# Start-up of the attention kernel: padded DRAM pitch for the q/k parts, reordered first-batch stores, loads and value jobs, and new PE filler matmuls

A Trainium2 kernel in raw Bass, reviewed for correctness before it was run.

## The reference

~~~python
import numpy as np
import jax
import jax.numpy as jnp
def _softmax(x, axis=-1):
    return jax.nn.softmax(x, axis=axis)
def _gelu(x):
    return jax.nn.gelu(x, approximate=True)
def _silu(x):
    return jax.nn.silu(x)
def _sigmoid(x):
    return jax.nn.sigmoid(x)
def _layernorm(x, axis=-1, eps=1e-05):
    m = jnp.mean(x, axis=axis, keepdims=True)
    v = jnp.var(x, axis=axis, keepdims=True)
    return (x - m) / jnp.sqrt(v + eps)
def _scatter_add(tgt, idx, src, axis=0):
    return tgt.at[idx].add(src)
def _segment_sum(src, seg, n):
    return jax.ops.segment_sum(src, seg, n)
kernel_name = 'mk_seq_postln_d1_jaxref_r4_2717a1'
def setup_inputs(seed: int=0):
    np.random.seed(seed)
    _w = jnp.asarray
    def _L0_attn_setup():
        import jax, jax.numpy as jnp
        import numpy as np
        HIDDEN = 256
        HEADS = 16
        HEAD_DIM = HIDDEN // HEADS
        ROPE_BASE = 10000.0
        def _rope_cos_sin(seq_len, dim):
            inv_freq = 1.0 / ROPE_BASE ** (jnp.arange(0, dim, 2, dtype=jnp.float32) / dim)
            t = jnp.arange(seq_len, dtype=jnp.float32)
            freqs = jnp.einsum('i,j->ij', t, inv_freq)
            emb = jnp.concatenate([freqs, freqs], axis=-1)
            return (jnp.cos(emb), jnp.sin(emb))
        def _apply_rope(x, cos, sin):
            x1, x2 = (x[..., 0::2], x[..., 1::2])
            c = cos[..., :x1.shape[-1]]
            s = sin[..., :x1.shape[-1]]
            return jnp.concatenate([x1 * c - x2 * s, x1 * s + x2 * c], axis=-1)
        key = jax.random.key(seed)
        ks = jax.random.split(key, 9)
        B, S = (4, 512)
        lim = 1.0 / np.sqrt(HIDDEN)
        def lin(kw, kb):
            W = jax.random.uniform(kw, (HIDDEN, HIDDEN), jnp.float32, -lim, lim)
            b = jax.random.uniform(kb, (HIDDEN,), jnp.float32, -lim, lim)
            return (W, b)
        Wq, bq = lin(ks[0], ks[1])
        Wk, bk = lin(ks[2], ks[3])
        Wv, bv = lin(ks[4], ks[5])
        Wo, bo = lin(ks[6], ks[7])
        x = jax.random.normal(ks[8], (B, S, HIDDEN), jnp.float32)
        return {'x': x, 'Wq': Wq, 'bq': bq, 'Wk': Wk, 'bk': bk, 'Wv': Wv, 'bv': bv, 'Wo': Wo, 'bo': bo}
    _L0_attn_in = _L0_attn_setup()
    def _L0_ffn_setup():
        import jax, jax.numpy as jnp
        import numpy as np
        EPS = 1e-05
        def _quantize(W):
            gamma = jnp.mean(jnp.abs(W))
            return jnp.clip(jnp.round(W / (gamma + EPS)), -1.0, 1.0)
        key = jax.random.key(seed)
        k_x, k_w1, k_b1, k_w2, k_b2 = jax.random.split(key, 5)
        n_embd = 256
        d_ff = 4 * n_embd
        B, S = (4, 1024)
        bound1 = 1.0 / np.sqrt(n_embd)
        bound2 = 1.0 / np.sqrt(d_ff)
        x = jax.random.normal(k_x, (B, S, n_embd), dtype=jnp.float32)
        W1 = jax.random.uniform(k_w1, (d_ff, n_embd), jnp.float32, -bound1, bound1)
        b1 = jax.random.uniform(k_b1, (d_ff,), jnp.float32, -bound1, bound1)
        W2 = jax.random.uniform(k_w2, (n_embd, d_ff), jnp.float32, -bound2, bound2)
        b2 = jax.random.uniform(k_b2, (n_embd,), jnp.float32, -bound2, bound2)
        return {'x': x, 'W1': W1, 'b1': b1, 'W2': W2, 'b2': b2}
    _L0_ffn_in = _L0_ffn_setup()
    _d = {'L0_attn_x': _L0_attn_in['x'], 'L0_attn_Wq': _L0_attn_in['Wq'], 'L0_attn_bq': _L0_attn_in['bq'], 'L0_attn_Wk': _L0_attn_in['Wk'], 'L0_attn_bk': _L0_attn_in['bk'], 'L0_attn_Wv': _L0_attn_in['Wv'], 'L0_attn_bv': _L0_attn_in['bv'], 'L0_attn_Wo': _L0_attn_in['Wo'], 'L0_attn_bo': _L0_attn_in['bo'], 'L0_ffn_W1': _L0_ffn_in['W1'], 'L0_ffn_b1': _L0_ffn_in['b1'], 'L0_ffn_W2': _L0_ffn_in['W2'], 'L0_ffn_b2': _L0_ffn_in['b2']}
    _x0 = _d['L0_attn_x']
    _d['L0_attn_x'] = jax.random.normal(jax.random.fold_in(jax.random.key(seed), 1), (16, 1024, 256), dtype=_x0.dtype)
    del _x0
    return _d
def reference(L0_attn_x, L0_attn_Wq, L0_attn_bq, L0_attn_Wk, L0_attn_bk, L0_attn_Wv, L0_attn_bv, L0_attn_Wo, L0_attn_bo, L0_ffn_W1, L0_ffn_b1, L0_ffn_W2, L0_ffn_b2):
    def _L0_attn_ref(x, Wq, bq, Wk, bk, Wv, bv, Wo, bo):
        import jax, jax.numpy as jnp
        import numpy as np
        HIDDEN = 256
        HEADS = 16
        HEAD_DIM = HIDDEN // HEADS
        ROPE_BASE = 10000.0
        def _rope_cos_sin(seq_len, dim):
            inv_freq = 1.0 / ROPE_BASE ** (jnp.arange(0, dim, 2, dtype=jnp.float32) / dim)
            t = jnp.arange(seq_len, dtype=jnp.float32)
            freqs = jnp.einsum('i,j->ij', t, inv_freq)
            emb = jnp.concatenate([freqs, freqs], axis=-1)
            return (jnp.cos(emb), jnp.sin(emb))
        def _apply_rope(x, cos, sin):
            x1, x2 = (x[..., 0::2], x[..., 1::2])
            c = cos[..., :x1.shape[-1]]
            s = sin[..., :x1.shape[-1]]
            return jnp.concatenate([x1 * c - x2 * s, x1 * s + x2 * c], axis=-1)
        B, S, _ = x.shape
        scale = HEAD_DIM ** (-0.5)
        def proj(W, b):
            y = jnp.einsum('bsd,ed->bse', x, W) + b
            return y.reshape(B, S, HEADS, HEAD_DIM).transpose(0, 2, 1, 3)
        q = proj(Wq, bq)
        k = proj(Wk, bk)
        v = proj(Wv, bv)
        cos, sin = _rope_cos_sin(S, HEAD_DIM)
        cos = cos[None, None]
        sin = sin[None, None]
        q = _apply_rope(q, cos, sin) * scale
        k = _apply_rope(k, cos, sin)
        attn = jnp.einsum('bhsd,bhtd->bhst', q, k)
        attn = jax.nn.softmax(attn, axis=-1)
        out = jnp.einsum('bhst,bhtd->bhsd', attn, v)
        out = out.transpose(0, 2, 1, 3).reshape(B, S, HIDDEN)
        return jnp.einsum('bsd,ed->bse', out, Wo) + bo
    def _L0_ffn_ref(x, W1, b1, W2, b2):
        import jax, jax.numpy as jnp
        import numpy as np
        EPS = 1e-05
        def _quantize(W):
            gamma = jnp.mean(jnp.abs(W))
            return jnp.clip(jnp.round(W / (gamma + EPS)), -1.0, 1.0)
        Wq1 = _quantize(W1)
        Wq2 = _quantize(W2)
        h = jax.nn.relu(jnp.einsum('bsd,fd->bsf', x, Wq1) + b1)
        out = jnp.einsum('bsf,df->bsd', h, Wq2) + b2
        return out
    x = L0_attn_x
    x = _layernorm(x + _L0_attn_ref(x, L0_attn_Wq, L0_attn_bq, L0_attn_Wk, L0_attn_bk, L0_attn_Wv, L0_attn_bv, L0_attn_Wo, L0_attn_bo), axis=-1)
    x = _layernorm(x + _L0_ffn_ref(x, L0_ffn_W1, L0_ffn_b1, L0_ffn_W2, L0_ffn_b2), axis=-1)
    return x
_drawn_inputs = setup_inputs
def setup_inputs(seed=0):
    import zlib
    import numpy as np
    out = dict(_drawn_inputs(seed))
    spreads = {}
    factors = {'L0_attn_Wq': 8.0,
     'L0_attn_bq': 8.0,
     'L0_attn_Wk': 8.0,
     'L0_attn_bk': 8.0,
     'L0_attn_Wv': 4.871,
     'L0_ffn_b1': 21.642,
     'L0_ffn_b2': 64.0,
     'L0_attn_bv': 4.683,
     'L0_attn_bo': 2.807}
    for name, (base, spread) in spreads.items():
        noise = np.random.default_rng([zlib.crc32(name.encode()), seed]).standard_normal(out[name].shape)
        drawn = base * np.exp(spread * noise) if base else spread * noise
        out[name] = jnp.asarray(drawn.astype(out[name].dtype))
    for name, factor in factors.items():
        out[name] = (out[name] * factor).astype(out[name].dtype)
    return out
~~~

## The kernel before

This version passed the check below.

Parts that the change does not touch are left out, as marked.

~~~python
import numpy as np
import concourse.bass as bass
from concourse import mybir
from contextlib import ExitStack
B, S, D = 16, 1024, 256
H, HD = 16, 16
F = 1024
P = 128
G = 4
HG = H // G
TQ = S // G
TL = TQ // P
TT = S // P
KC = D // P
FT = F // P
QH = 2
NQ = S // QH
STEPS = QH * TT
VW = HD + 1
PARTS = 2
TERMS = 3
ROWS = TERMS * HD
MROWS = 2
UPPER = P // 2
RING = 3
SC_BANKS = 2
MS_BANKS = 3
HALF = HG // 2
Q_PARTS = [0, 0, 1]
K_PARTS = [0, 1, 0]
EPS = 1e-5
Q_SCALE = HD ** -0.5
NS1 = HG * TT * 2
OWN_STEPS = 4
HALF_TILES = NS1 // QH
IN_WAIT = 12
TERNARY_PIECES = 4
JOBS_BEHIND = ("e0", "o0", "v0", "t3a", "f0", "f2", "g0", "g2")
PROJ_JOBS = {1: [{2: "e0", 3: "e1", 4: "o0", 5: "o1", 6: "v0", 7: "v1"}],
             2: [{0: "e0", 1: "e1", 2: "o0", 3: "o1", 4: "v0", 5: "v1"}, {8: "e0", 9: "e1", 10: "o0", 11: "o1", 12: "v0", 13: "v1"}]}
TAIL_JOBS = {0: "t3a", 1: "t3b", 6: "t4", 8: "f0", 9: "f1", 10: "f2", 11: "f3", 12: "g0", 13: "g1", 14: "g2", 15: "g3"}
SPLIT_STEP = 14
SPARE_WEIGH = 3
FILL_AT_START = 12
FILL_FROM = 20
FILL_COLUMNS = (192, 320, 256)
FILL_AT_END = 5
SECOND_SPLIT_STEP = 5
RECIP_AT = (10, 3)
FIRST_RECIP_AT = (11, 3)
HEADS_SIDE_BY_SIDE = (0, 2, 1, 3)
LOW_STEPS = {61: 0, 62: 1}
FIRST_NORM = {(1, 1): "sum 0", (1, 2): "sum 1", (1, 3): "stats 0", (3, 2): "stats 1", (3, 3): "moments 0"}
SECOND_SUMS = {(15, 1): "sum 0", (15, 2): "sum 1"}
LAST_PERIOD = 11
LAST_JOBS = {0: "t3a", 1: "t3b", 6: "t4", 7: "f0", 8: "f1", 9: "f2", 10: "f3", 13: "g0", 14: "g1", 15: "g2", 16: "g3"}
LAST_FIRST_NORM = {(1, 1): "sum 0", (1, 2): "sum 1", (2, 1): "stats 0", (2, 3): "stats 1", (3, 0): "moments 0"}
LAST_SECOND_NORM = {(16, 1): "sum 0", (16, 2): "sum 1", (17, 1): "stats 0", (17, 3): "stats 1", (18, 0): "moments 0"}
LAST_RECIP_AT = (3, 3)
LAST_LOW_AT = (6, 2)
SECOND_NORM = {(6, 1): "stats 0", (8, 1): "stats 1", (8, 3): "moments 0"}
NORM_BEFORE_LAST = {(0, 1): "stats 0", (0, 3): "stats 1", (2, 0): "moments 0"}
MAXIMA_AT = {(OWN_STEPS, 0): "combine 1", (OWN_STEPS, 1): "turn 1",
             (OWN_STEPS + TT, 0): "combine 0", (OWN_STEPS + TT, 1): "turn 0"}
def projected(b, g):
# ... lines 66 to 115 left out
FIRST_TILES = in_first_unit()
FIRST_ORDER = [*range(0, HALF_TILES, 2), *range(1, HALF_TILES, 2)]
def maxima_of(b, g, part):
# ... lines 119 to 122 left out
    return kind, b + (g + ahead) // G, (g + ahead) % G, qh
def tile_of(n):
    k, upper = n // 4, n % 4 < 2
    return HALF * upper + k // (TT // 2) % HALF, k // TT * (TT // 2) + k % (TT // 2), n % 2
def operands_of(b, g, n):
    j, qt, kh = tile_of(n)
    unit, half = half_at(b, g, qt // (TT // QH))
    return unit, j, half * (TT // QH) + qt % (TT // QH), kh
def wait_used(engine, semaphore, count):
    if count > 0:
        engine.wait_ge(semaphore, count)
def build(nc, x, xt, wqk, bqk, wv, bvc, wo, bo, w1, b1, w2, b2, rope, ident, out):
    fp32 = mybir.dt.float32
    bf16 = mybir.dt.bfloat16
    fp32r = mybir.dt.float32r
    ALU = mybir.AluOpType
    ACT = mybir.ActivationFunctionType
    AX = mybir.AxisListType
    qk_d = nc.dram_tensor("qk_parts", (B, 2, D, PARTS, S), fp32).ap()
    v_d = nc.dram_tensor("v_ones", (B, G, P, TT * HG * VW), fp32).ap()
    at_d = nc.dram_tensor("attention", (B, G, P, S), fp32).ap()
    rd_d = nc.dram_tensor("reciprocals", (B, G, H, TQ), fp32).ap()
    m_d = nc.dram_tensor("maxima", (B, G, QH, MROWS, HG * S), fp32).ap()
    with ExitStack() as ctx:
        def sb(name, shape, dt=fp32):
            return ctx.enter_context(nc.sbuf_tensor(name, shape, dt))
        def pb(name, shape):
            return ctx.enter_context(nc.psum_tensor(name, shape, fp32))
        def sem(name):
            return ctx.enter_context(nc.semaphore(name))
        id_sb = sb("id_sb", [P, P])
        ones = sb("ones", [P, P])
        wqk_r = [sb(f"wqk_r{i}", [P, KC, 2, 2, P], fp32r) for i in range(2)]
        bqk_sb = sb("bqk_sb", [P, 2, 2])
        wv_r = [sb(f"wv_r{i}", [P, KC, D], fp32r) for i in range(2)]
        wo_sb = sb("wo_sb", [P, KC, D])
        wo_r = [sb(f"wo_r{i}", [P, KC, D], fp32r) for i in range(2)]
# ... lines 160 to 177 left out
        rot = sb("rot", [P, 2, 2, TQ])
        parts = sb("parts", [P, 2, 2, PARTS, TQ], fp32r)
        v_st = sb("v_st", [P, G, TL, HG, VW])
        qa = [sb(f"qa{i}", [P, HALF, S], fp32r) for i in range(RING + 1)]
        ka = [sb(f"ka{i}", [P, HALF, S], fp32r) for i in range(RING + 1)]
        v_sb = [sb(f"v_sb{i}", [P, TT, HG, VW]) for i in range(2)]
        prob = [sb(f"prob{i}", [P, HG, NQ]) for i in range(2)]
# ... lines 185 to 272 left out
        QK_DMAS = 2 * 2 * TERMS
# ... lines 274 to 312 left out
        def parts_stored_before(b, g):
            return upto(b, g, 32, 0) - 32 * G
        def operand(ring, b, g, j, rows):
            base = j // HALF * UPPER
            return ring[slot_of(b, g)][base:base + rows, j % HALF, :]
# ... lines 318 to 370 left out
        def _(sp):
# ... lines 372 to 375 left out
            def v_out(b, g):
                sp.wait_ge(s["v_taken"], upto(b, g, 2, 2))
                sp.dma_start(v_d[b].rearrange("g p n -> p g n")[:, :, g * TL * HG * VW:(g + 1) * TL * HG * VW],
                             (v_st if b else first_values[g])[:, :, :, :, :].rearrange("p g t h c -> p g (t h c)")).then_inc(s["v_stored"], 16)
            def parts_out(b, g):
                sp.wait_ge(s["parts_done"], upto(b, g, 1, 1))
# ... lines 382 to 386 left out
            def first_heads_out(g):
                sp.wait_ge(s["parts_done"], g + 1)
                first_parts_out(g, 0, P // G)
            def first_parts_out(g, begin, end):
                for i in range(2):
                    sp.dma_start(qk_d[0, i].rearrange("(p e) a t -> p e a t", e=2)[begin:end, :, :, g * TQ:(g + 1) * TQ],
# ... lines 393 to 399 left out
            def load_qk(b, g):
                if g == 0:
                    sp.wait_ge(s["v_stored"], upto(b, G, 16, 0))
                    sp.wait_ge(s["parts_stored"], parts_stored_before(b, G))
                wait_used(sp, s["s2_ready"], upto(b, g, HG * STEPS, (1 - RING) * HG * STEPS))
                load_rows(b, g, slice(0, S), qk_loaded[slot_of(b, g)])
            def load_v(b, g, qh=0):
                i = values_of(b, g, qh)
                sp.dma_start(v_sb[i][:, :, :, :].rearrange("p t h c -> p (t h c)"), v_d[b, half_at(b, g, qh)[0]]
                             ).then_inc(v_loaded[i], 16)
            def move_maxima(b, g, qh):
                sp.wait_ge(s["mx_taken"], upto(b, g, QH, qh + 1))
                for m in range(MROWS):
# ... lines 413 to 462 left out
            def unit(b, g, tail, first, tail_before):
# ... lines 464 to 489 left out
                for at in proj[-1:]:
                    proj_out(*at)
            def batch(b, tail=True, first=False, tail_before=True):
                for g in range(G):
                    unit(b, g, tail, first, tail_before)
# ... lines 495 to 533 left out
            def last_batch():
                b = B - 1
                for st_ in range(G * STEPS):
# ... lines 537 to 554 left out
                    if st_ % TT == 5 and st_ < (G * QH - 1) * TT:
                        after = QH * g + qh + 1
                        move_maxima(b, after // QH, after % QH)
                    if st_ == 6:
                        sp.wait_ge(s["s2_ready"], upto(b, 0, HG * STEPS, 0))
# ... lines 560 to 580 left out
            sp.dma_start(cs_sb[:, :, TQ:S], rope[:, :, 1, TQ:S]).then_inc(s["rope_loaded"], 16)
            sp.dma_start(prob[0][:, :, :].rearrange("p h q -> p (h q)").rearrange("p (c f) -> p c f", c=KC),
                         w1.rearrange("(c p) f -> p c f", p=P)).then_inc(s["w1_loaded"], 16)
            sp.dma_start(prob[1][:, :, :].rearrange("p h q -> p (h q)").rearrange("p (c f) -> p c f", c=FT),
                         w2.rearrange("(c p) f -> p c f", p=P)).then_inc(s["w2_loaded"], 16)
            sp.dma_start(id_sb[:, :], ident).then_inc(s["consts_loaded"], 16)
            sp.dma_start(wo_sb[:, :, :], wo.rearrange("(c p) f -> p c f", p=P)).then_inc(s["consts_loaded"], 16)
            sp.dma_start(bo_sb[:, :], bo.partition_broadcast(P)).then_inc(s["consts_loaded"], 16)
            sp.dma_start(b2_sb[:, :], b2.partition_broadcast(P)).then_inc(s["consts_loaded"], 16)
            sp.dma_start(b1_sb[:, :], b1).then_inc(s["consts_loaded"], 16)
            sp.dma_start(bvc_sb[:, :], bvc).then_inc(s["consts_loaded"], 16)
            v_out(0, 0)
            parts_out(0, 0)
            first_heads_out(1)
            sp.wait_ge(s["rows_set"], 2)
            for at in range(2):
                sp.wait_ge(first_stored[at], 32)
            load_side(sp, 1, 0, 0, slice(0, NQ), s["first_rows"])
            first_heads_out(2)
            first_parts_out(1, P // G, P)
            first_heads_out(3)
            sp.wait_ge(s["v_stored"], 16)
            v_out(0, 1)
            for at in range(2, G):
                sp.wait_ge(first_stored[at], 32)
            load_side(sp, 1, 0, 0, slice(NQ, S), qk_loaded[0])
            v_out(0, 2)
            for at in range(2, G):
                first_parts_out(at, P // G, P)
            v_out(0, 3)
            proj_in(1, 0)
            for at in range(1, G):
                sp.wait_ge(first_stored[at], 64)
            sp.wait_ge(s["v_stored"], 16 * G)
            load_v(0, 0)
            sp.wait_ge(s["rows_set"], 2 * RING + 2)
            load_qk(0, 1)
            move_maxima(0, 0, 0)
            sp.wait_ge(s["bias_ready"], 1)
            for piece in range(TERNARY_PIECES):
                columns = slice(piece % 2 * (F // 2), (piece % 2 + 1) * (F // 2))
                sp.dma_start(raw_again[piece], w1[piece // 2 * P:(piece // 2 + 1) * P, columns]).then_inc(s["w1_again"], 16)
            for piece in range(TERNARY_PIECES):
                sp.dma_start(raw_again[TERNARY_PIECES + piece].rearrange("p (c f) -> p c f", c=2),
                             w2.rearrange("(c p) f -> p c f", p=P)[:, 2 * piece:2 * piece + 2, :]).then_inc(s["w2_again"], 16)
            sp.wait_ge(s["abs_summed"], 2)
            batch(0, tail=False, first=True, tail_before=False)
            batch(1, tail_before=False)
            for b in range(2, B - 2):
                batch(b)
            batch(B - 2)
            last_batch()
            sp.wait_ge(s["out_stored"], 16 * B * G)
        @block.tensor
        def _(pe):
            halves = [0]
            turned = [0]
            begun = {}
            def in_halves(banks, terms, phase, first=True, last=True, tell=None):
                if phase == 1 and first:
                    if tell:
# ... lines 642 to 644 left out
                for n, pair in enumerate(terms):
                    for half in range(2):
                        out_ = half ^ phase
                        stationary, moving = pair[out_]
                        rows = slice(half * UPPER, (half + 1) * UPPER)
                        done = nc.tensor.matmul(banks[out_], stationary[rows], moving[rows],
                                                start=(first and phase == 0 and n == 0),
                                                stop=(last and phase == 1 and n == len(terms) - 1))
# ... lines 653 to 658 left out
                return done
            def proj_job(b, g, kind, phase, bank_free, x_parts=xt_r, banks=job):
                if phase == 0 and kind == "e":
                    pe.wait_ge(s["xt_low"], upto(b, g, 1, 1))
# ... lines 663 to 666 left out
                for c in range(KC):
                    for wp, xp in ((0, 0), (1, 0), (0, 1)):
                        if kind == "v":
                            terms.append([(x_parts[xp][:, c, i * P:(i + 1) * P], wv_r[wp][:, c, :]) for i in range(2)])
                        else:
                            terms.append([(wqk_r[wp][:, c, i, "eo".index(kind), :], x_parts[xp][:, c, :]) for i in range(2)])
                columns = slice(TQ, 2 * TQ) if kind == "v" else slice(0, TQ)
                last = in_halves([bank[:, columns] for bank in banks[0:2]], terms, phase,
                                 tell=("v_half", upto(b, g, 1, 1)) if kind == "v" else None)
                full = {"e": "even", "o": "odd", "v": "v"}[kind]
# ... lines 677 to 680 left out
            def tail_job(b, g, name, phase, bank_free):
                banks = [bank[:, 0:TQ] for bank in job]
                if phase == 0:
                    if name[0:2] == "t3" and name != "t3b":
# ... lines 685 to 690 left out
                if name == "t4":
                    if phase == 1:
                        return bank_free
                    for n in range(KC * TL):
                        for half in range(2):
                            rows = slice(half * UPPER, (half + 1) * UPPER)
                            last = nc.tensor.transpose(banks[half][:, n * UPPER:(n + 1) * UPPER],
                                                       h1[rows, n % TL, n // TL * P:(n // TL + 1) * P], id_sb[rows, rows])
                    last.then_inc(s["t4_ready"], 1)
                    return [("split_low", upto(b, g, 1, 1))] if b >= B - 2 else [("t4_taken", upto(b, g, 2, 2))]
                if name[0:2] == "t3":
                    terms = [[((att_t, ar)[ap][:, c, tl * P:(tl + 1) * P], wo_r[wp][:, c, :]) for tl in range(TL)]
                             for c in range(KC) for wp, ap in ((0, 0), (1, 0), (0, 1))]
                    last = in_halves(banks, terms, phase)
                if phase == 0:
# ... lines 706 to 822 left out
            def late_second(g, part, phase):
# ... lines 824 to 833 left out
                terms = [[(hid_r_of[g][low][:, f, (half ^ phase) * P:((half ^ phase) + 1) * P], w2_sb[:, f, :]) for half in range(2)]
                         for f in hidden for low in range(2)]
                cross([pair], [bank[:, 0:TQ] for bank in pairs_of[pair]], terms, phase, (0, 1) if first else (), last, "t6_ready" if last else None)
            def whole(job_, *args):
                for phase in range(2):
                    free = job_(*args[:3], phase, *args[3:])
                return free
            def maximum(tiles):
                for b, g, at, n in tiles:
# ... lines 843 to 845 left out
                    wait_used(pe, s["s1_taken"], maxima_before(upto(b, g, NS1, at)))
                    nc.tensor.matmul(maximum_bank(upto(b, g, NS1, at))[:, :], operand(qa, b, unit_, j, ROWS)[:, qt * P:(qt + 1) * P],
                                     operand(ka, b, unit_, j, ROWS)[:, kh * 512:(kh + 1) * 512], start=True, stop=True
                                     ).then_inc(s["s1_ready"], 1)
            def scores(b, g, st_, j, tiles):
# ... lines 851 to 858 left out
                head = head_at(b, g, st_, j)
                nc.tensor.matmul(score_bank(upto(b, g, HG * STEPS, n))[:, :], operand(ka, b, unit_, head, ROWS + MROWS)[:, tt * P:(tt + 1) * P],
                                 operand(qa, b, unit_, head, ROWS + MROWS)[:, half * NQ:(half + 1) * NQ], start=True, stop=True
                                 ).then_inc(s["s2_ready"], 1)
                maximum(tiles)
            def weigh(b, g, st_, begin=0, end=NQ):
# ... lines 865 to 874 left out
                for j in range(HG):
                    last = nc.tensor.matmul(ob[32 * j:32 * j + VW, begin:end], v_sb[values][:, tt, j, :], prob[st_ % 2][:, j, begin:end],
                                            start=(tt == 0 and begin == 0), stop=(tt == TT - 1 and end == NQ))
                if end == NQ:
# ... lines 879 to 884 left out
            def run(job_, free):
                stage, at, name = job_
                if stage == "proj":
                    return proj_job(*at, name[0], int(name[1]), free)
                if name[0] == "g":
                    part = int(name[1])
# ... lines 891 to 893 left out
                return tail_job(*at, name, int(name == "t3b"), free)
            def batch(b, tail=True, last=False, first=False):
                free = [("bias_folded", 1), ("thr_half", 1)] + ([("ternary_done", 2 * TERNARY_PIECES)] if b else []) + ([("t6_taken", upto(b, 0, TL, -G * TL))] if tail else [])
                spare = False
                for g in range(G):
# ... lines 899 to 903 left out
                        if spare:
                            for what, n in () if after_spare else free:
                                wait_used(pe, s[what], n)
                            at_end = maximum_tiles(b, g, 4 * st_ + 3, last)[-1]
                            free = [("exp_done", upto(b, g, HG * STEPS, HG * (st_ + 1))),
                                    ("s1_taken", upto(at_end[0], at_end[1], NS1, at_end[2] + 1))]
                        for j in range(HG):
                            scores(b, g, st_, j, tiles[j])
                            if j == (3 if behind else 1):
                                for job_ in jobs:
                                    free = run(job_, free)
                            if j == 3 and last and g * STEPS + st_ in LOW_STEPS:
                                low_output(2, LOW_STEPS[g * STEPS + st_])
                            if (jobs or spare) and j == (SPARE_WEIGH if spare else 1 if behind else 3):
                                weigh_before(b, g, st_, first, 0, NQ)
                            elif not jobs and not spare and j % 2 == 1:
                                weigh_before(b, g, st_, first, j // 2 * (NQ // 2), (j // 2 + 1) * (NQ // 2))
                return free
            def fill(columns):
                nc.tensor.matmul(job[0][:, 0:columns], operand(qa, 0, 0, 0, ROWS)[:, 0:P], operand(ka, 0, 0, 0, ROWS)[:, 0:columns], start=True, stop=True)
            pe.wait_ge(s["ones_set"], 1)
            for n in range(FILL_AT_START):
                nc.tensor.matmul(job[0][:, 0:P], ones[:, :], ones[:, :], start=True, stop=True)
            frees = {"e": [], "o": [], "v": []}
            order = [(g, kind) for g in range(G) for kind in "eo"]
            for g, kind in order[0:4] + [(0, "v")] + order[4:] + [(g, "v") for g in range(1, G)]:
                pe.wait_ge(s["weights_low"], 1 + "eov".index(kind))
                free = frees["e"] if (g, kind) == (2, "v") else [("v_taken", 4)] if (g, kind) == (3, "v") else frees[kind]
                frees[kind] = whole(proj_job, 0, g, kind, free, first_r[g], first_value_banks[g] if kind == "v" else first_banks[kind])
            for name in ("even_taken", "odd_taken"):
                pe.wait_ge(s[name], 2 * G)
            pe.wait_ge(s["first_rows"], 16 * QK_DMAS)
            for i, n in enumerate(FIRST_ORDER):
                if i == SC_BANKS:
                    pe.wait_ge(s["v_taken"], 2 * G)
                if i == HALF_TILES // 2:
                    pe.wait_ge(qk_loaded[0], loads_of(0, 0))
                if i == HALF_TILES // 2 + len(free_banks):
                    pe.wait_ge(s["abs_summed"], 2)
                    nc.tensor.matmul(job[1][:, TQ:TQ + 2], ones[:, :], asum[:, :], start=True, stop=True).then_inc(s["sums_ready"], 1)
                    pe.wait_ge(s["consts_loaded"], 96)
                    pe.wait_ge(s["bias_spread"], KC)
                    for c in range(KC):
                        last = nc.tensor.matmul(job[1][:, 0:D], y2[:, c, 0:P], wo_sb[:, c, :], start=(c == 0), stop=(c == KC - 1))
                    last.then_inc(s["bias_ready"], 1)
                wait_used(pe, s["s1_taken"], i + 1 - len(free_banks))
                j, qt, kh = tile_of(n)
                nc.tensor.matmul(free_banks[i % len(free_banks)][:, :], operand(qa, 0, 0, j, ROWS)[:, qt * P:(qt + 1) * P],
                                 operand(ka, 0, 0, j, ROWS)[:, kh * 512:(kh + 1) * 512], start=True, stop=True
                                 ).then_inc(s["s1_ready"], 1)
                if i >= FILL_FROM:
                    fill(FILL_COLUMNS[0])
            pe.wait_ge(s["s1_taken"], HALF_TILES)
            pe.wait_ge(s["rows_set"], 2 * RING)
            for n in range(HALF_TILES, HALF_TILES + IN_WAIT):
                maximum([(0, 0, n, n)])
                fill(FILL_COLUMNS[1])
            for n in range(FILL_AT_END):
                fill(FILL_COLUMNS[2])
            batch(0, tail=False, first=True)
            batch(1)
            for b in range(2, B - 2):
                batch(b)
            batch(B - 2)
            frees = batch(B - 1, last=True)
            end = B - 1
            weigh(end, G - 1, STEPS - 1)
            frees = run(("tail", (end, 1), "f2"), frees)
            turn_denominators()
            mid_output(1)
            spread_reciprocals()
            frees = run(("tail", (end, 1), "f3"), frees)
            high_output(2, 1)
            mid_output(0)
            high_output(2, 0, last=True)
            low_output(3, 0)
            high_output(3, 0)
            frees = run(("tail", (end, 1), "g0"), frees)
            low_output(3, 1)
            high_output(3, 1, last=True)
            frees = run(("tail", (end, 1), "g1"), frees)
            turn_norm(2)
# ... lines 986 to 1013 left out
        def _(act):
            def finish(job_):
                stage, at, name = job_
                {"proj": proj_job, "tail": tail_job}[stage](*at, name)
            def exps(b, g, st_, j):
                n = 4 * st_ + j
# ... lines 1020 to 1040 left out
            def split_x(b, g):
                act.wait_ge(s["xt_loaded"], upto(b, g, 16, 16) - G * 16)
                wait_used(act, s["v_ready"], upto(b, g, 1, 0))
                nc.scalar.activation(xt_r[0][:, :, :], xt_sb[:, :, :], ACT.Copy).then_inc(s["xt_high"], 1)
            def proj_job(b, g, name, tiles=(0,), banks=job):
                if name == "v1":
                    act.wait_ge(s["v_ready"], upto(b, g, 1, 1))
                    into = v_st if b else first_values[g]
                    if b or g == G - 1:
                        act.wait_ge(s["v_stored"], upto(b, g, 16, 0) if b else 16)
                    for tl in tiles:
                        done = nc.scalar.activation(
# ... lines 1053 to 1069 left out
            def tail_job(b, g, name):
                if name == "t4" and b >= B - 2:
                    take_turned(b, g, [bank[:, 0:TQ] for bank in job], h1_t[0])
                elif name == "t4":
                    act.wait_ge(s["t4_ready"], upto(b, g, 1, 1))
# ... lines 1075 to 1087 left out
            def take_last_hidden(g, n):
                bank = pairs_of[first_layer_at[g, n]][0][:, 0:TQ]
                act.wait_ge(s["f_ready"], upto(B - 1, g, FT // 2, n + 1))
                nc.scalar.activation(hid_r_of[g][0][:, 2 * n, :], bank, ACT.Relu, bias=b1_sb[:, 2 * n:2 * n + 1])
                act.wait_ge(s["hid_low"], upto(B - 1, 2, FT // 2, n + 1 if g == G - 1 else 0))
                nc.scalar.activation(hid_of[n][:, 0, :], bank, ACT.Relu, bias=b1_sb[:, 2 * n:2 * n + 1]
                                     ).then_inc(s["f_even_taken"], 1)
            def finish_rest(job_):
                stage, at, name = job_
                if name in ("f1", "f3"):
                    take_hidden(*at, int(name[1]), job[0][:, TQ:2 * TQ])
            def batch(b, tail=True, first=False):
                for g in range(G):
                    for st_ in range(STEPS):
# ... lines 1102 to 1135 left out
            nc.scalar.activation(bqk_sb[:, 0, :], bqk_sb[:, 0, :], ACT.Copy, scale=Q_SCALE).then_inc(s["bias_scaled"], 1)
            split_first(1)
            act.wait_ge(s["ones_set"], 1)
            act.wait_ge(s["bias_scaled"], 1)
            proj_job(0, 0, "e1", (0, 1), first_banks["e"])
            act.wait_ge(s["values_loaded"], 16)
            nc.scalar.activation(wv_r[0][:, :, :].rearrange("p c f -> p (c f)"), wv_raw, ACT.Copy).then_inc(s["weights_high"], 1)
            split_first(2)
            proj_job(0, 0, "o1", (0, 1), first_banks["o"])
            split_first(3)
            proj_job(0, 1, "e1", (0, 1), first_banks["e"])
            proj_job(0, 1, "o1", (0, 1), first_banks["o"])
            round_first(0)
            proj_job(0, 0, "v1", (0, 1), first_value_banks[0])
            for g in (2, 3):
                proj_job(0, g, "e1", (0, 1), first_banks["e"])
                proj_job(0, g, "o1", (0, 1), first_banks["o"])
                round_first(g - 1)
            for at in range(2):
                act.wait_ge(first_stored[at], 32)
            load_side(act, 0, 0, 0, slice(0, NQ), s["first_rows"])
            proj_job(0, 1, "v1", (0, 1), first_value_banks[1])
            round_first(G - 1)
            proj_job(0, 2, "v1", (0, 1), first_value_banks[2])
            proj_job(0, 3, "v1", (0, 1), first_value_banks[3])
            def sum_absolutes(n):
                act.wait_ge(s[("w1_loaded", "w2_loaded")[n]], 16)
                wait_used(act, s["abs_summed"], n)
                nc.scalar.activation(scratch, prob[n][:, :, :].rearrange("p h q -> p (h q)"),
                                     ACT.Abs, accum_out=asum[:, n:n + 1]).then_inc(s["abs_summed"], 1)
            sum_absolutes(0)
            for at in range(2, G):
                act.wait_ge(first_stored[at], 32)
            load_side(act, 0, 0, 0, slice(NQ, S), qk_loaded[0])
            sum_absolutes(1)
            split_x(1, 0)
            act.wait_ge(s["consts_loaded"], 96)
            batch(0, tail=False, first=True)
            batch(1)
            for b in range(2, B - 2):
                batch(b)
            batch(B - 2)
# ... lines 1178 to 1187 left out
        def _(dve):
            def maximum(tiles):
                for b, g, at, n in tiles:
                    j, qt, kh = tile_of(n)
                    if at % HALF_TILES == 0:
                        wait_used(dve, s["max_done"], upto(b, g, QH, at // HALF_TILES + 1 - 2 * QH))
# ... lines 1194 to 1217 left out
            def take_key_half(b, g, name):
                if name == "v1":
                    dve.wait_ge(s["v_ready"], upto(b, g, 1, 1))
                    wait_used(dve, s["v_stored"], upto(b, g, 16, 0))
                    nc.vector.tensor_copy(v_st[:, :, 1, :, 0:HD], job[1][:, TQ:TQ + D].rearrange("p (g h c) -> p g h c", g=G, h=HG)
                                          ).then_inc(s["v_taken"], 1)
# ... lines 1224 to 1328 left out
            def last_batch():
                b = B - 1
                for st_ in range(G * STEPS):
                    g = st_ // STEPS
                    for part in range(4):
# ... lines 1334 to 1341 left out
                        for k, r in last_tails_at(st_):
                            if (r, part) == LAST_RECIP_AT and k <= G:
                                invert(*last_tail(k + 1))
                            if (r, part) == LAST_LOW_AT:
                                take_turned_low(*last_tail(k), [bank[:, 0:TQ] for bank in job], h1_t)
                        if (st_, part) == (51, 3):
                            dve.wait_ge(s["low_den_loaded"], 16)
# ... lines 1349 to 1352 left out
                        for stage, at, name in last_jobs(st_):
                            if name in ("f1", "f3") and part in (1, 2):
                                p = part - 1
                                take_hidden(*at, int(name[1]) - 1 + p, job[1][:, p * TQ:(p + 1) * TQ])
            def batch(b, tail=True, tail_before=True):
                for g in range(G):
                    before = b - 1 + (g - 1) // G, (g - 1) % G
# ... lines 1360 to 1384 left out
            def split_first(g):
                dve.wait_ge(s["xt_high"], g + 1)
                nc.vector.tensor_tensor(first_r[g][1][:, :, :], first_x[g][:, :, :], first_r[g][0][:, :, :], ALU.subtract
                                        ).then_inc(s["xt_low"], 1)
            def first_low(g):
                out_ = first_parts[g]
                for e in range(2):
# ... lines 1392 to 1396 left out
            def first_maxima(begin, end):
                for i in range(begin, end):
                    j, qt, kh = tile_of(FIRST_ORDER[i])
                    dve.wait_ge(s["s1_ready"], i + 1)
                    nc.vector.reduce_max(mxp[0][:, kh, j * TT + qt:j * TT + qt + 1], free_banks[i % len(free_banks)][:, :], AX.X).then_inc(s["s1_taken"], 1)
# ... lines 1402 to 1404 left out
            for e in range(2):
                dve.wait_ge(s["weights_high"], e + 1)
                nc.vector.tensor_tensor(wqk_r[1][:, :, :, e, :], wqk_raw.rearrange("p (c i e m) -> p e c i m", c=KC, i=2, e=2)[:, e],
                                        wqk_r[0][:, :, :, e, :], ALU.subtract).then_inc(s["weights_low"], 1)
            dve.wait_ge(s["ones_set"], 1)
            dve.wait_ge(s["weights_low"], 2)
            dve.wait_ge(s["first_rope"], 16)
            for g in range(G):
                if g == 1:
                    dve.wait_ge(s["rope_loaded"], 16)
                rotate_even(dve, nc.vector, 0, g, first_rot[g])
                if g == 0:
                    dve.wait_ge(s["weights_high"], 3)
                    nc.vector.tensor_tensor(wv_r[1][:, :, :].rearrange("p c f -> p (c f)"), wv_raw, wv_r[0][:, :, :].rearrange("p c f -> p (c f)"),
                                            ALU.subtract).then_inc(s["weights_low"], 1)
                    dve.wait_ge(s["xt_low"], 2)
                    split_first(2)
                    dve.wait_ge(s["weights_low"], 3)
                rotate_odd(dve, nc.vector, 0, g)
                if g == 0:
                    split_first(3)
                if g > 0:
                    first_low(g - 1)
                add_first(g)
            first_low(G - 1)
            first_maxima(0, HALF_TILES // 2)
            dve.wait_ge(s["consts_loaded"], 96)
            for c in range(KC):
                nc.vector.tensor_scalar(y2[:, c, 0:P], ones[:, :], bvc_sb[:, c:c + 1], None, ALU.mult
                                        ).then_inc(s["bias_spread"], 1)
            first_maxima(HALF_TILES // 2, HALF_TILES)
            dve.wait_ge(s["mx_cleared"], 1)
            for kind in ("combine", "turn"):
                take_maxima(kind, 0, 0, 0)
            dve.wait_ge(s["abs_summed"], 2)
            dve.wait_ge(s["sums_ready"], 1)
            dve.wait_ge(s["bias_ready"], 1)
            nc.vector.tensor_scalar(thr[:, 1, :], job[1][:, TQ:TQ + 2], 1.0 / (D * F), EPS, ALU.mult, ALU.add
                                    ).then_inc(s["thr_half"], 1)
            dve.wait_ge(s["thr_half"], 1)
            nc.vector.tensor_scalar(thr[:, 0, :], thr[:, 1, :], 0.5, None, ALU.mult).then_inc(s["thr_half"], 1)
            dve.wait_ge(s["thr_half"], 2)
            nc.vector.tensor_scalar(thr[:, 1, :], thr[:, 0, :], -1.0, None, ALU.mult).then_inc(s["thresholds_set"], 1)
            nc.vector.tensor_tensor(bo_sb[:, :], job[1][:, 0:D], bo_sb[:, :], ALU.add).then_inc(s["bias_folded"], 1)
            maximum([(0, 0, n, n) for n in range(HALF_TILES, HALF_TILES + IN_WAIT)])
            batch(0, tail=False, tail_before=False)
# ... lines 1451 to 1459 left out
            for n in range(2):
                columns = slice(n * TQ, (n + 1) * TQ)
                nc.vector.tensor_tensor(high_heads[:, columns], sc[0][:, columns], at_st[1][:, columns], ALU.mult).then_inc(s["high_scaled"], 1)
            for p in range(2):
                take_hidden(B - 1, 1, 2 + p, job[1][:, p * TQ:(p + 1) * TQ])
# ... lines 1465 to 1495 left out
        def _(pool):
# ... lines 1497 to 1650 left out
            def unit(b, g, tail, tail_before):
# ... lines 1652 to 1702 left out
                if prepared(b, g)[0] >= 0:
                    normalise(*prepared(b, g))
            def batch(b, tail=True, tail_before=True):
                for g in range(G):
                    unit(b, g, tail, tail_before)
# ... lines 1708 to 1711 left out
            for i in range(2 * RING + 2):
# ... lines 1713 to 1716 left out
                base = i % 2 * UPPER
                nc.gpsimd.memset(ka[i // 2][base + ROWS - HD:base + UPPER, :, :].bitcast(fp32), 1.0).then_inc(s["rows_set"], 1)
                pool.wait_ge(s["rows_set"], i + 1)
            split_x(1, 0)
# ... lines 1721 to 1725 left out
            split_output_weights()
            pool.wait_ge(s["bias_folded"], 1)
            batch(0, tail=False, tail_before=False)
            batch(1, tail_before=False)
# ... lines 1730 to 1747 left out
def rope_table():
# ... lines 1749 to 1754 left out
    return np.ascontiguousarray(np.tile(table, (H, 1, 1, 1)).astype(np.float32))
def kernel(**inputs):
# ... lines 1757 to 1782 left out
    args = [nc.dram_tensor(n, v.shape, mybir.dt.from_np(v.dtype), kind="ExternalInput").ap() for n, v in arrays.items()]
    args.append(nc.dram_tensor("out", (B, S, D), mybir.dt.float32, kind="ExternalOutput").ap())
# ... lines 1785 to 1788 left out
~~~

## The change

The change shortens the start-up before the steady batches. It pads each row of `qk_d` by `P` elements so that row strides are no longer a large power of two. It also reorders the first stores, loads, value evacuations and low-part subtractions so that each is issued nearer to when its input is ready. The filler matmuls that keep the PE clock up now run on the row half that the current maximum tile leaves idle, with 512 and 192 columns per tile. A final series fills both halves side by side, one job bank each, after the bias has been read out.

~~~diff
--- before.py
+++ after.py
@@ -19,8 +19,9 @@
 VW = HD + 1
 PARTS = 2
 TERMS = 3
 ROWS = TERMS * HD
+PITCH = S + P
 MROWS = 2
 UPPER = P // 2
 RING = 3
 SC_BANKS = 2
@@ -40,12 +41,12 @@
              2: [{0: "e0", 1: "e1", 2: "o0", 3: "o1", 4: "v0", 5: "v1"}, {8: "e0", 9: "e1", 10: "o0", 11: "o1", 12: "v0", 13: "v1"}]}
 TAIL_JOBS = {0: "t3a", 1: "t3b", 6: "t4", 8: "f0", 9: "f1", 10: "f2", 11: "f3", 12: "g0", 13: "g1", 14: "g2", 15: "g3"}
 SPLIT_STEP = 14
 SPARE_WEIGH = 3
-FILL_AT_START = 12
-FILL_FROM = 20
-FILL_COLUMNS = (192, 320, 256)
-FILL_AT_END = 5
+FILL_AT_START = 17
+FILL_FROM = 16
+FILL_COLUMNS = (512, 192)
+FILL_AT_END = 10
 SECOND_SPLIT_STEP = 5
 RECIP_AT = (10, 3)
 FIRST_RECIP_AT = (11, 3)
 HEADS_SIDE_BY_SIDE = (0, 2, 1, 3)
@@ -137,9 +138,9 @@
     fp32r = mybir.dt.float32r
     ALU = mybir.AluOpType
     ACT = mybir.ActivationFunctionType
     AX = mybir.AxisListType
-    qk_d = nc.dram_tensor("qk_parts", (B, 2, D, PARTS, S), fp32).ap()
+    qk_d = nc.dram_tensor("qk_parts", (B, 2, D, PARTS, PITCH), fp32).ap()
     v_d = nc.dram_tensor("v_ones", (B, G, P, TT * HG * VW), fp32).ap()
     at_d = nc.dram_tensor("attention", (B, G, P, S), fp32).ap()
     rd_d = nc.dram_tensor("reciprocals", (B, G, H, TQ), fp32).ap()
     m_d = nc.dram_tensor("maxima", (B, G, QH, MROWS, HG * S), fp32).ap()
@@ -595,28 +596,27 @@
             sp.wait_ge(s["rows_set"], 2)
             for at in range(2):
                 sp.wait_ge(first_stored[at], 32)
             load_side(sp, 1, 0, 0, slice(0, NQ), s["first_rows"])
+            sp.wait_ge(s["v_stored"], 16)
             first_heads_out(2)
-            first_parts_out(1, P // G, P)
             first_heads_out(3)
-            sp.wait_ge(s["v_stored"], 16)
             v_out(0, 1)
             for at in range(2, G):
                 sp.wait_ge(first_stored[at], 32)
             load_side(sp, 1, 0, 0, slice(NQ, S), qk_loaded[0])
+            for at in range(1, G):
+                first_parts_out(at, P // G, P)
             v_out(0, 2)
-            for at in range(2, G):
-                first_parts_out(at, P // G, P)
             v_out(0, 3)
             proj_in(1, 0)
             for at in range(1, G):
                 sp.wait_ge(first_stored[at], 64)
             sp.wait_ge(s["v_stored"], 16 * G)
             load_v(0, 0)
+            move_maxima(0, 0, 0)
             sp.wait_ge(s["rows_set"], 2 * RING + 2)
             load_qk(0, 1)
-            move_maxima(0, 0, 0)
             sp.wait_ge(s["bias_ready"], 1)
             for piece in range(TERNARY_PIECES):
                 columns = slice(piece % 2 * (F // 2), (piece % 2 + 1) * (F // 2))
                 sp.dma_start(raw_again[piece], w1[piece // 2 * P:(piece // 2 + 1) * P, columns]).then_inc(s["w1_again"], 16)
@@ -918,10 +918,13 @@
                                 weigh_before(b, g, st_, first, 0, NQ)
                             elif not jobs and not spare and j % 2 == 1:
                                 weigh_before(b, g, st_, first, j // 2 * (NQ // 2), (j // 2 + 1) * (NQ // 2))
                 return free
-            def fill(columns):
-                nc.tensor.matmul(job[0][:, 0:columns], operand(qa, 0, 0, 0, ROWS)[:, 0:P], operand(ka, 0, 0, 0, ROWS)[:, 0:columns], start=True, stop=True)
+            def fill(j, columns, bank=job[0]):
+                nc.tensor.matmul(bank[:, 0:columns], operand(qa, 0, 0, j, ROWS)[:, 0:P], operand(ka, 0, 0, j, ROWS)[:, 0:columns], start=True, stop=True)
+            def fill_other_half(n):
+                for columns in FILL_COLUMNS:
+                    fill((tile_of(n)[0] + HALF) % HG, columns)
             pe.wait_ge(s["ones_set"], 1)
             for n in range(FILL_AT_START):
                 nc.tensor.matmul(job[0][:, 0:P], ones[:, :], ones[:, :], start=True, stop=True)
             frees = {"e": [], "o": [], "v": []}
@@ -951,16 +954,18 @@
                 nc.tensor.matmul(free_banks[i % len(free_banks)][:, :], operand(qa, 0, 0, j, ROWS)[:, qt * P:(qt + 1) * P],
                                  operand(ka, 0, 0, j, ROWS)[:, kh * 512:(kh + 1) * 512], start=True, stop=True
                                  ).then_inc(s["s1_ready"], 1)
                 if i >= FILL_FROM:
-                    fill(FILL_COLUMNS[0])
+                    fill_other_half(n)
             pe.wait_ge(s["s1_taken"], HALF_TILES)
             pe.wait_ge(s["rows_set"], 2 * RING)
             for n in range(HALF_TILES, HALF_TILES + IN_WAIT):
                 maximum([(0, 0, n, n)])
-                fill(FILL_COLUMNS[1])
+                fill_other_half(n)
+            pe.wait_ge(s["bias_folded"], 1)
             for n in range(FILL_AT_END):
-                fill(FILL_COLUMNS[2])
+                for half in range(2):
+                    fill(half * HALF, TQ, job[half])
             batch(0, tail=False, first=True)
             batch(1)
             for b in range(2, B - 2):
                 batch(b)
@@ -1150,14 +1155,14 @@
             for g in (2, 3):
                 proj_job(0, g, "e1", (0, 1), first_banks["e"])
                 proj_job(0, g, "o1", (0, 1), first_banks["o"])
                 round_first(g - 1)
+            for g in (1, 2):
+                proj_job(0, g, "v1", (0, 1), first_value_banks[g])
             for at in range(2):
                 act.wait_ge(first_stored[at], 32)
             load_side(act, 0, 0, 0, slice(0, NQ), s["first_rows"])
-            proj_job(0, 1, "v1", (0, 1), first_value_banks[1])
             round_first(G - 1)
-            proj_job(0, 2, "v1", (0, 1), first_value_banks[2])
             proj_job(0, 3, "v1", (0, 1), first_value_banks[3])
             def sum_absolutes(n):
                 act.wait_ge(s[("w1_loaded", "w2_loaded")[n]], 16)
                 wait_used(act, s["abs_summed"], n)
@@ -1419,13 +1424,13 @@
                                             ALU.subtract).then_inc(s["weights_low"], 1)
                     dve.wait_ge(s["xt_low"], 2)
                     split_first(2)
                     dve.wait_ge(s["weights_low"], 3)
+                if g > 0:
+                    first_low(g - 1)
                 rotate_odd(dve, nc.vector, 0, g)
                 if g == 0:
                     split_first(3)
-                if g > 0:
-                    first_low(g - 1)
                 add_first(g)
             first_low(G - 1)
             first_maxima(0, HALF_TILES // 2)
             dve.wait_ge(s["consts_loaded"], 96)
~~~

## The check

The check is the build for the chip, then a run in the instruction-level simulator with its race detector on. The run must end, and the outputs must be finite and agree with the reference within bounds. The ways it can end:

A. it passes
B. a data race: two accesses to the same memory (SBUF, PSUM or DRAM) that nothing orders, a PSUM bank conflict among them
C. a semaphore race: a wait that different increments can meet, or an increment or clear that is not ordered with a wait and can change what the wait sees
D. deadlock or hang: instructions wait on each other for ever, whether the build finds the cycle, the simulator stops, or the run times out
E. NaN or inf turns up in an output or on the way
F. wrong values: finite, but they differ from the reference by more than the check allows
G. a read of memory that was never written or still holds another tile's data, or an access out of bounds
H. the build refuses the kernel: no space, an operand or instruction that the hardware rules do not allow, or a check of the builder such as low-precision accumulation
I. the chip stops the program with an error

## The review, before the run

**DRAM pitch.** The visible store slices `g * TQ:(g + 1) * TQ`, and `load_rows` is called with `slice(0, S)`. A pitch of 1152 leaves the pad untouched as long as the hidden loaders slice columns too. The `(p e) a t` view still has regular strides.

**SP order.** `sp.wait_ge(s["v_stored"], 16)` still stands before `v_out(0, 1)`, so the 16 can only come from `v_out(0, 0)`. The second `load_side` still follows `first_stored[2..3] >= 32`. The remaining `first_parts_out` calls are issued after those waits, so they cannot help to meet the 32. The later wait for 64 still covers all three groups. `move_maxima(0, 0, 0)` needs `mx_taken`, which comes from GpSimd work on DVE's maxima that does not depend on `load_qk(0, 1)`. No cycle appears.

**ACT order.** `v1` for groups 1 and 2 now precedes the `first_stored` wait.
- PE issues (1,v) and (2,v) after (3,o). They need `v_taken` from group 0 and the even banks freed by `e1` of group 3, all earlier on ACT.
- Group 3 keeps its `v_stored` wait.
- The remaining doubt is whether `first_values[1]` or `[2]` aliases a buffer in flight. That declaration is hidden.

**DVE order.** `first_low(g - 1)` needs `round_first(g - 1)`, which on ACT follows `o1` of group g. That should need only `rotate_odd(g - 1)`, already done. There is no deadlock.

**Fill operands.** The fill reads `qa` columns 0:128 and `ka` columns 0:512, rows 0:48 of either half. `first_rows` at `16 * QK_DMAS` covers both sides and all heads, and the first sixteen real tiles already use all four heads. Nothing is read unwritten, and the MROWS rows are not touched.

**Fill against readers.** `job[0]` has no reader here, because even, odd and value evacuations are all awaited by i = 2. `job[1]` is filled only after `bias_folded`. DVE reaches that after waiting on `thr_half`, so both reads of `job[1]` are finished.

**Fill against fill: the least trusted place.** The old fill always used head 0, so every fill wrote `job[0]` from rows 0–63. `fill_other_half` takes `(tile_of(n)[0] + HALF) % HG`, and its default bank is `job[0]` for both halves.

In FIRST_ORDER the tile's half flips on every trip: n = 1 is upper, 3 lower, 5 upper. The filler therefore writes `job[0]` from rows 0–63 on one trip and from rows 64–127 on the next, over the same columns and all quadrants. No semaphore is attached to any fill. `wait_used(pe, s["s1_taken"], i + 1 - len(free_banks))` only reaches back several tiles.

Matmuls on disjoint row groups run concurrently. The Trainium skill's PSUM page says that two TensorE writes from different row tiles into one bank and quadrant collide. Between trips a main tile on the previous fill's half separates the issue times, but it does not wait for that fill's completion.

At the end even that separation is missing. Tile n = 43 has 43 % 4 = 3, so it is on the lower half, and its fills (512, then 192) write `job[0]` from the upper half. The next PE work is `pe.wait_ge(s["bias_folded"], 1)`. That is already met: with `MS_BANKS = 3`, tile 43 needs tile 40 taken, and DVE takes that tile after folding the bias. Then `fill(0, TQ, job[0])` writes the same bank from the lower half at once.

The rest of the kernel avoids this pattern. `in_halves` sends `out_ = half ^ phase`, so within a phase each bank belongs to one half. It also has a special branch at the start of phase 1, partly hidden, which probably waits for phase 0. The final loop's `job[half]` follows the same rule; `fill_other_half` does not.

**Numerics.** The fills are discarded and later jobs begin with `start=True`, so the values should not change. The open question is whether the detector checks PE writes from different row tiles.

Chances: A 38, B 48, C 2, D 3, E 1, F 2, G 2, H 3, I 1.
Forecast: B

## The result

The version failed with a data race.

~~~text
PsumBankConflict: PSUM bank conflict (core 0): PE WRITE(job0) and the earlier PE WRITE(job0) both use PSUM bank 6, partitions 0-31, and nothing orders them: the earlier instruction is PE instruction #324 and engine PE is only synchronized with PE instructions through #318. PSUM collision: two Tensor Engine matmuls from different row tiles (stationary operands at SBUF partitions 0 and 64, tiling mode 64x128) write the same PSUM bank quadrant (partitions 0-127 and 0-127) without ordering. The PE array runs different row tiles of one tiling mode concurrently; on trn2 this is NRT error 1004 (PSUM_COLLISION) at 4 or more fp32 columns per matmul and silently wrong sums at 1-2 columns. Order the two with a semaphore wait, or put them on different banks. (neuron-cc's scheduler fences such pairs, in a pass concourse does not run; Tile serializes the accesses to each PSUM bank.)
Prior Instruction I-3831 :  PE Matmult out=[dt.float32@job0_set:[[512, 128], [1, 192]]] in=[dt.float32r@ka0_set:[[2048, 48], [1, 192]], dt.float32r@qa0_set:[[2048, 48], [1, 128]]] start_tensor_calc=True stop_tensor_calc=True tile_size=(64, 128) tile_position=(0, 0) 
Current Instruction I-3834 :  PE Matmult out=[dt.float32@job0_set:[[512, 128], [1, 512]]] in=[dt.float32r@ka0_set+131072:[[2048, 48], [1, 512]], dt.float32r@qa0_set+131072:[[2048, 48], [1, 128]]] start_tensor_calc=True stop_tensor_calc=True tile_size=(64, 128) tile_position=(64, 0) 
  Fil
~~~

## The repair

A later version passed the same check. Against the failing version:

~~~diff
--- before.py
+++ after.py
@@ -37,19 +37,18 @@
 IN_WAIT = 12
 TERNARY_PIECES = 4
 JOBS_BEHIND = ("e0", "o0", "v0", "t3a", "f0", "f2", "g0", "g2")
 PROJ_JOBS = {1: [{2: "e0", 3: "e1", 4: "o0", 5: "o1", 6: "v0", 7: "v1"}],
              2: [{0: "e0", 1: "e1", 2: "o0", 3: "o1", 4: "v0", 5: "v1"}, {8: "e0", 9: "e1", 10: "o0", 11: "o1", 12: "v0", 13: "v1"}]}
 TAIL_JOBS = {0: "t3a", 1: "t3b", 6: "t4", 8: "f0", 9: "f1", 10: "f2", 11: "f3", 12: "g0", 13: "g1", 14: "g2", 15: "g3"}
 SPLIT_STEP = 14
 SPARE_WEIGH = 3
 FILL_AT_START = 17
-FILL_FROM = 16
 FILL_COLUMNS = (512, 192)
 FILL_AT_END = 10
 SECOND_SPLIT_STEP = 5
 RECIP_AT = (10, 3)
 FIRST_RECIP_AT = (11, 3)
 HEADS_SIDE_BY_SIDE = (0, 2, 1, 3)
 LOW_STEPS = {61: 0, 62: 1}
 FIRST_NORM = {(1, 1): "sum 0", (1, 2): "sum 1", (1, 3): "stats 0", (3, 2): "stats 1", (3, 3): "moments 0"}
 SECOND_SUMS = {(15, 1): "sum 0", (15, 2): "sum 1"}
@@ -916,20 +915,21 @@
                                 low_output(2, LOW_STEPS[g * STEPS + st_])
                             if (jobs or spare) and j == (SPARE_WEIGH if spare else 1 if behind else 3):
                                 weigh_before(b, g, st_, first, 0, NQ)
                             elif not jobs and not spare and j % 2 == 1:
                                 weigh_before(b, g, st_, first, j // 2 * (NQ // 2), (j // 2 + 1) * (NQ // 2))
                 return free
             def fill(j, columns, bank=job[0]):
                 nc.tensor.matmul(bank[:, 0:columns], operand(qa, 0, 0, j, ROWS)[:, 0:P], operand(ka, 0, 0, j, ROWS)[:, 0:columns], start=True, stop=True)
             def fill_other_half(n):
+                j = (tile_of(n)[0] + HALF) % HG
                 for columns in FILL_COLUMNS:
-                    fill((tile_of(n)[0] + HALF) % HG, columns)
+                    fill(j, columns, job[j // HALF])
             pe.wait_ge(s["ones_set"], 1)
             for n in range(FILL_AT_START):
                 nc.tensor.matmul(job[0][:, 0:P], ones[:, :], ones[:, :], start=True, stop=True)
             frees = {"e": [], "o": [], "v": []}
             order = [(g, kind) for g in range(G) for kind in "eo"]
             for g, kind in order[0:4] + [(0, "v")] + order[4:] + [(g, "v") for g in range(1, G)]:
                 pe.wait_ge(s["weights_low"], 1 + "eov".index(kind))
                 free = frees["e"] if (g, kind) == (2, "v") else [("v_taken", 4)] if (g, kind) == (3, "v") else frees[kind]
                 frees[kind] = whole(proj_job, 0, g, kind, free, first_r[g], first_value_banks[g] if kind == "v" else first_banks[kind])
@@ -948,26 +948,24 @@
                     pe.wait_ge(s["bias_spread"], KC)
                     for c in range(KC):
                         last = nc.tensor.matmul(job[1][:, 0:D], y2[:, c, 0:P], wo_sb[:, c, :], start=(c == 0), stop=(c == KC - 1))
                     last.then_inc(s["bias_ready"], 1)
                 wait_used(pe, s["s1_taken"], i + 1 - len(free_banks))
                 j, qt, kh = tile_of(n)
                 nc.tensor.matmul(free_banks[i % len(free_banks)][:, :], operand(qa, 0, 0, j, ROWS)[:, qt * P:(qt + 1) * P],
                                  operand(ka, 0, 0, j, ROWS)[:, kh * 512:(kh + 1) * 512], start=True, stop=True
                                  ).then_inc(s["s1_ready"], 1)
-                if i >= FILL_FROM:
-                    fill_other_half(n)
             pe.wait_ge(s["s1_taken"], HALF_TILES)
             pe.wait_ge(s["rows_set"], 2 * RING)
+            pe.wait_ge(s["bias_folded"], 1)
             for n in range(HALF_TILES, HALF_TILES + IN_WAIT):
                 maximum([(0, 0, n, n)])
                 fill_other_half(n)
-            pe.wait_ge(s["bias_folded"], 1)
             for n in range(FILL_AT_END):
                 for half in range(2):
                     fill(half * HALF, TQ, job[half])
             batch(0, tail=False, first=True)
             batch(1)
             for b in range(2, B - 2):
                 batch(b)
             batch(B - 2)
             frees = batch(B - 1, last=True)
~~~

## Which parts matter

Each of these was run through the same check:

- only the part of the repair at lines 925 to 926 (from `for columns in FILL_COLUMNS:`) of the failing version: failed with a data race ("PsumBankConflict: PSUM bank conflict (core 0): DVE READ(job1) and the earlier PE WRITE(job1) both use PSUM bank 7, partitions 0-31, and nothing orders them: the earlier instruction is PE instruction #381 and engine DVE is only synchronized with PE instructions through #370. Two engines may not access one 2048-byte PSUM bank within the same 32-partition quadrant at the same time, reads included and whether or not their bytes overlap (here partitions 0-127 on PE and 0-127 on DVE): the bank is one single-ported RAM per partition and the hardware does not ar")
- only the part of the repair at lines 957 to 961 (from `if i >= FILL_FROM:`) of the failing version: failed with a data race, as before
- only the part of the repair at lines 964 to 964 (from `pe.wait_ge(s["bias_folded"], 1)`) of the failing version: failed with a data race, as before
- the repair without its part at lines 46 to 46 (from `FILL_FROM = 16`) of the failing version: passed the check
- the repair without its part at lines 925 to 926 (from `for columns in FILL_COLUMNS:`) of the failing version: failed with a data race, as before
- the repair without its part at lines 964 to 964 (from `pe.wait_ge(s["bias_folded"], 1)`) of the failing version: passed the check

## Why

`fill_other_half` picks the filler's head as `(tile_of(n)[0] + HALF) % HG` but leaves the bank at the default `bank=job[0]`. Heads 0 and 1 lie on partitions 0–63 and heads 2 and 3 on 64–127, because `operand` uses `base = j // HALF * UPPER`. One bank is therefore written from both row tiles.

HALF_TILES is 32 and FIRST_ORDER runs through the even tiles, then the odd. Trip 16 is n = 1: `n % 4 < 2` holds, so the tile's head is 2 and the fill's head is 0. Trip 17 is n = 3: the tile's head is 0 and the fill's head is 2. The halves swap on every trip.

The tool's pair has this shape. The earlier write is 192 columns from `ka0_set` at tile position (0, 0). The later is 512 columns from `ka0_set+131072`, and 131072 / 2048 is partition 64. That is the last fill of one trip and the first fill of the next, heads 0 then 2. Trips 16 and 17 are the earliest that fit, but the instruction numbers cannot be counted out because lines are omitted.

No fill increments a semaphore. The waits on `s1_taken` reach back only to older main tiles, hence "through #318" against #324. The version before used head 0 for every such fill, so only one row tile was involved.

**What the repair does**
- Lines 925 to 926, `fill(j, columns, job[j // HALF])`, give each half its own bank. The repair without them failed as before, so this repair needs them.
- Alone they are not enough: the check then reports a DVE read of `job1` against a PE write of `job1`. Upper-half fills now go to `job[1]`, which, once PE has written them, holds the absolute sums and the bias product that is to be folded into `bo_sb`, until DVE has read both. After the sums and bias matmuls, a 512-column fill there would also overwrite those results. Which of the two DVE reads was reported is not shown.
- Lines 957 to 961 remove the fills from the first loop and put `pe.wait_ge(s["bias_folded"], 1)` ahead of the second, so no such fill touches `job[1]` until DVE has read it. Alone they failed as before, since the second loop still sent both halves to `job[0]`.

By reading, both halves of lines 957 to 961 are needed once the banks are split. First-loop fills would hit `job[1]` while its results are waiting. Without the moved wait, the first upper-half fills of the second loop, at n = 34, would have only takes of first-loop tiles before them (`s1_taken >= 32`), and DVE reads `job[1]` after its 32nd take. Neither half was run separately.

Dropping the old wait (line 964) and the constant `FILL_FROM` (line 46) has nothing to do with it: the repair without either one passed. The two needed parts together, with both leftovers kept, were not run.

The repair is a cure: each bank now receives the `fill` matmuls from one row tile only, the same assignment as phase 0 of `in_halves` (`out_ = half ^ phase`) and as the final loop's `job[half]`. It does give up the filler in the first loop. What that costs in PE clock is not shown.

The repair leaves `PITCH` and the reordering on SP, ACT and DVE as they were, and the check passes with them, so they play no part.

## On a chip

Yes, it can do harm: the Trainium skill's page on PSUM reports that two TensorE writes from different row tiles of one tiling mode into one bank and quadrant raise error 1004 at four or more fp32 columns, and these fills have 192 and 512. Whether the reported pair would overlap in time is not shown, since a main tile on the earlier fill's rows stands between the two; the fills on either side of the already-met wait on `bias_folded` are closer together.

## The review in hindsight

The review named the fault and the right letter. The deciding step was to work out `tile_of(n)` for n = 1, 3 and 5 and compare the half of each fill with its bank: "The filler therefore writes `job[0]` from rows 0–63 on one trip and from rows 64–127 on the next". It then checked that no fill carries a semaphore and that the `s1_taken` wait reaches only older tiles, which is what the tool's "#318" says.

It also set the helper against `in_halves` and the final loop, where each bank belongs to one half. The repair adopts that mapping.

The 38 left on a pass came from an open question it stated honestly: whether the detector checks PE against PE. The chip rule was already in its hands, and the run shows that the detector enforces it.

## What to carry to other kernels

When a matmul's operands move to other partitions, work out its row tile as well as its output bank: PE program order does not order two different row tiles of one tiling mode that write one bank and quadrant, even if the results are thrown away. Give each row tile its own bank, or make the later write wait on a semaphore that the earlier one, or a matmul issued between the two, increments; a wait that covers only older matmuls does not order them. Before moving such writes to another bank, list who still has to read that bank; here the bank split alone only exchanged a PE–PE conflict for one with a DVE read.
